# A change to a kernel

A Trainium2 kernel in raw Bass. Each change is traced through the code before it is run; then its result is given, and at the end why.

## The inputs

From the reference program:

~~~python
kernel_name = 'mk_audio_tower_d1_tok_audfeat1024_r4_93ba7c'
~~~

The reference program's inputs, by name, type and shape:

~~~text
x: float32 [32, 375, 256]
L0_tok_conv_w: float32 [256, 256, 2]
L0_tok_conv_b: float32 [256]
L0_tok_ln_gamma: float32 [256]
L0_tok_ln_beta: float32 [256]
L0_attn_W_q: float32 [256, 256]
L0_attn_W_k: float32 [256, 256]
L0_attn_W_v: float32 [256, 256]
L0_attn_W_o: float32 [256, 256]
L0_attn_W_down_kv: float32 [256, 64]
L0_attn_W_up_k: float32 [64, 256]
L0_attn_W_up_v: float32 [64, 256]
L0_ffn_gate_w: float32 [16, 256]
L0_ffn_Wg: float32 [16, 1024, 256]
L0_ffn_Wu: float32 [16, 1024, 256]
L0_ffn_Wd: float32 [16, 256, 1024]
L0_ffn_Sg: float32 [512, 256]
L0_ffn_Su: float32 [512, 256]
L0_ffn_Sd: float32 [256, 512]
~~~

## The kernel

This version passes the check below. Parts that the changes do not touch are left out, as marked.

~~~python
import numpy as np
import concourse.bass as bass
from concourse import mybir
from contextlib import ExitStack
F32, F16, I32 = mybir.dt.float32, mybir.dt.float16, mybir.dt.int32
ALU = mybir.AluOpType
ACT = mybir.ActivationFunctionType
AX = mybir.AxisListType
B, S, D = 32, 188, 256
HT = S // 2
TILES = 2 * B
T = B * S
NH, HD = 16, 16
E, CAP = 16, 2 * T // 16
FF, SF = 4 * D, 2 * D
DL = 64
ROW = D + E
WSCALE = 64.0
HSCALE = 4.0
EPS = 1e-5
RING = 4
CH = T // 8
NJ = CH // HT
SLOT_A, SLOT_B = 24, 32
SLOT_TILES = 6
GROUP = 4
CHUNK = 2 * S
C_ID, C_ONES, C_LOW, C_DECAY = 0, 128, 256, 384
C_MASK = C_DECAY + 2 * S
C_TOK = C_MASK + 1
C_BIT = C_TOK + 2 * 64
C_EPS = C_BIT + 32
C_IOTA = C_EPS + 1
C_ALL = C_IOTA + 32
W_CONV, W_Q, W_K, W_V, W_O = 0, 1024, 2048, 3072, 3584
W_GATE = 4608
W_SG = W_GATE + 2 * E
W_SU, W_SD = W_SG + 2 * SF, W_SG + 4 * SF
W_ALL = W_SD + 4 * D
class Chain:
    def __init__(self, eng, sem):
        self.eng, self.sem, self.base, self.n = eng, sem, 0, 0
    def link(self, ins):
        self.mark(ins)
        self.wait()
    def mark(self, ins):
        ins.then_inc(self.sem, 1)
        self.n += 1
    def wait(self):
        self.eng.wait_ge(self.sem, self.base + self.n)
    def enter(self, i, per):
        self.start, self.per, self.n = self.base + self.n, per, 0
        self.base = self.start + i * per
    def leave(self, trips):
        assert self.n == self.per, (self.n, self.per)
        self.base, self.n = self.start + trips * self.per, 0
def build(nc, x_t, conv_w, conv_b, gamma, beta, wq, wk_t, wv_t, wo, w_down, w_up_k, w_up_v, gate, s_g, s_u, s_d,
          e_g, e_u, e_d, const, out):
    xtab = nc.dram_tensor("token_table", (T, ROW), F32)
    sctab = nc.dram_tensor("score_table", (E, T), F32)
    ctx = ExitStack()
    with ctx:
        def sb(name, shape, dt=F32):
            return ctx.enter_context(nc.sbuf_tensor(name, shape, dt))
        def sem(name):
            return ctx.enter_context(nc.semaphore(name))
        bank = [ctx.enter_context(nc.psum_tensor(f"bank{i}", [128, 512], F32)) for i in range(8)]
        C = sb("constants", [128, C_ALL])
        ident = C[:, C_ID:C_ID + 128]
        H = sb("hidden", [128, TILES, D])
        MV = sb("mean_var", [128, TILES, 2])
        RSTD = sb("rstd", [128, TILES, 1])
        WH = sb("weights_hi", [128, W_ALL], F16)
        WL = sb("weights_lo", [128, W_ALL], F16)
        ARENA = sb("arena", [128, 25000])
        class Place:
            def __init__(self, at=0):
                self.at = at
            def __call__(self, cols, dt=F32):
                words = cols if dt in (F32, I32) else (cols + 1) // 2
                v = ARENA[:, self.at:self.at + words]
                self.at += words
                assert self.at <= 25000, self.at
                return v if dt == F32 else v.bitcast(dt)
        at0 = Place()
        WS = at0(W_ALL)
        WKT, WVT = at0(512), at0(512)
        WDN, WUK, WUV = at0(128), at0(512), at0(256)
        M1 = at0(256)
        BIAS, GAM, BET = at0(D), at0(D), at0(D)
        XS = [at0(4 * S) for _ in range(2)]
        XH = [at0(4 * S, F16) for _ in range(2)]
        XL = [at0(4 * S, F16) for _ in range(2)]
        STAT = [at0(6) for _ in range(2)]
        AGGR, MVB = at0(4).rearrange("p (t n) -> p t n", t=2), [at0(4).rearrange("p (t n) -> p t n", t=2) for _ in range(2)]
        SDB = [at0(2) for _ in range(2)]
        LN = [at0(D) for _ in range(4)]
        SD = at0(TILES)
        at2 = Place()
        XN = at2(2 * D)
        XTH, XTL = (at2(2 * S, F16) for _ in range(2))
        QH = at2(4 * S, F16)
        QX = [at2(4 * S, F16) for _ in range(2)]
        KH = [at2(4 * S, F16) for _ in range(2)]
        KL = [at2(4 * S, F16) for _ in range(2)]
        V = [at2(2 * NH * 32) for _ in range(2)]
        SC = [at2(2 * S) for _ in range(RING)]
        P = [at2(2 * S) for _ in range(RING)]
        PT = [at2(2 * S) for _ in range(RING)]
        MAX, NEG = at2(2 * NH), at2(2 * NH)
        SUMS = [at2(2 * NH) for _ in range(2)]
        RS = at2(2 * NH * 32)
        OS, ON = at2(4 * S), at2(4 * S)
        OH, OX = at2(4 * S, F16), at2(4 * S, F16)
# ... lines 115 to 117 left out
        XTOK = {"hi": at3(2 * T, F16), "lo": at3(2 * T, F16)}
        TOKH, TOKL = (v.rearrange("p (c n) -> p c n", c=2) for v in XTOK.values())
        at4 = Place(at3.at)
        ROWS = [at3(2 * GROUP * ROW) for _ in range(2)]
        LMAX, LSUM, LINV = at3(8), at3(8), at3(8)
        LEXP = at3(8 * E)
        SD2 = at3(TILES)
        SCT = [at3(2 * GROUP * HT) for _ in range(2)]
        SC8 = at4(CH)
        HIT = at4(CH)
        BITI, THR, CAND, GAIN, COUNT = at4(32, I32), at4(1, I32), at4(1, I32), at4(1, I32), at4(1)
        search_end = at4.at
        SGEL, SHF = [at4(CHUNK) for _ in range(2)], [at4(CHUNK) for _ in range(RING)]
        SHH = [at4(4 * CHUNK, F16) for _ in range(2)]
        SHL = [at4(4 * CHUNK, F16) for _ in range(2)]
        SOUT = [at4(4 * D) for _ in range(2)]
        at5 = Place()
        QE = 4
        QC = QE * 64
        BO = [at5(SLOT_B * QC, F16) for _ in range(2)]
        assert at5.at <= at4.at
        at5 = Place(search_end)
        ONE, EQ, RANK = at5(CH), at5(CH), at5(CH)
        CGT, CEQ, NEED, LASTC, OFF = at5(1), at5(1), at5(1), at5(1), at5(1)
        SLF = at5(8 * 128)
        SLI, SAI = at5(8 * 128, I32), at5(8 * 128, I32)
        A16, B16, TH16, TL16 = (at5(8 * 128, F16) for _ in range(4))
        I32T, ILOW = at5(E * SLOT_A), at5(E * SLOT_A)
        HW = H[:, :, :].rearrange("p t n -> p (t n)")
        AO = [HW[:, i * 24 * QC:(i + 1) * 24 * QC].bitcast(F16) for i in range(2)]
        IDX = sb("slot_tokens", [128, E, SLOT_TILES], I32)
        WEH = [HW[:, i * 3072:(i + 1) * 3072].bitcast(F16) for i in range(2)]
        WEL = [HW[:, 6144 + i * 3072:6144 + (i + 1) * 3072].bitcast(F16) for i in range(2)]
        EO = [HW[:, 12288 + i * 1536:12288 + (i + 1) * 1536] for i in range(2)]
        at6 = Place()
        WST = at6(3 * 2048)
        XG = [at6(SLOT_TILES * ROW) for _ in range(2)]
        XGH, XGL = at6(2 * CAP, F16), at6(2 * CAP, F16)
        HEH, HEL = at6(8 * CAP, F16), at6(8 * CAP, F16)
        EGEL, EHF = [at6(CHUNK) for _ in range(2)], [at6(CHUNK) for _ in range(RING)]
        IDXS = [at6(SLOT_TILES, I32) for _ in range(2)]
        WT = [at6(SLOT_TILES) for _ in range(2)]
        engines_met = sem("engines_met")
        block = ctx.enter_context(nc.Block())
        met = {}
        def meet(eng):
            eng.drain().then_inc(engines_met, 1)
            met[id(eng)] = met.get(id(eng), 0) + 5
            eng.wait_ge(engines_met, met[id(eng)])
        const_in, weights_in, fold_in = sem("const_in"), sem("weights_in"), sem("fold_in")
        summed, half_added = sem("kv_summed"), sem("half_added")
        m1_done, m1_copied, fold_done, fold_copied = sem("m1_done"), sem("m1_copied"), sem("fold_done"), sem("fold_copied")
        hi_done, lo_done = sem("w_hi_done"), sem("w_lo_done")
        x_in = [sem("x_in0"), sem("x_in1")]
        xh_ready, xl_ready = sem("xh_ready"), sem("xl_ready")
        conv_done, conv_free, dve1 = sem("conv_done"), sem("conv_free"), sem("dve1")
        sd_done, norm_done, gam_done, bet_done, stat_done = (
            sem("sd_done"), sem("norm_done"), sem("gamma_done"), sem("beta_done"), sem("stat_done"))
        stats_ready = sem("stats_ready")
        dve_ln, sd2_done, rstd_done = sem("dve_ln"), sem("sd2_done"), sem("rstd_done")
        def split3(hi_a, lo_a, hi_b, lo_b):
            return ((hi_a, hi_b), (lo_a, hi_b), (hi_a, lo_b))
        scaled, exp_done, transposed, pv_done = sem("scaled+2"), sem("exp_done+4"), sem("transposed+4"), sem("pv_done+4")
        s_done = sem("scores_done")
        pt_ready = [sem("pt_even+1"), sem("pt_odd+1")]
        dve2 = sem("dve2")
        os_ready, rs_ready, rt_done2, on_ready, oh_ready, ox_ready, y_done, y_added = (
            sem(n) for n in ("os_ready", "rs_ready", "rs_turned", "on_ready", "oh_ready", "ox_ready", "y_done", "y_added"))
        xn_ready, xt_done, xth_ready, xtl_ready = (sem(n) for n in ("xn_ready", "xt_done", "xth_ready", "xtl_ready"))
        q_done, qh_ready, ql_ready = (sem(n) for n in ("q_done", "qh_ready", "ql_ready"))
        k_done, kh_ready, kl_ready, v_done, v_ready = (
            sem(n) for n in ("k_done", "kh_ready", "kl_ready", "v_done", "v_ready"))
        SBK, TBK, WBK, OBK = bank[0:2], bank[2:4], bank[4:6], bank[6:8]
        T_LAG, V_LAG = 3, 5
        def behind(s, lag, first):
            back, h = (1, s - lag + NH) if s < lag else (0, s - lag)
            return None if first and back else (back, h)
        def batches(eng, body):
            body(0, 0, True, False)
            with eng.Fori(0, B // 2 - 1) as i:
                body(2 * i + 1, 1, False, False)
                body(2 * i + 2, 0, False, False)
            body(B - 1, 1, False, True)
        def conv_batches(eng, body):
            body(0, 0, 0)
            body(1, 1, 1)
            with eng.Fori(1, B // 2) as i:
                body(2 * i, 0, 2)
                body(2 * i + 1, 1, 2)
        def hsplit(ap):
            return ap.rearrange("p (t n) -> p t n", t=2)
        row_ready, rt_done, rth_ready, rtl_ready = sem("row_ready"), sem("rt_done"), sem("rth_ready"), sem("rtl_ready+2")
        lg_done, lmax_done, lsub_done, lexp_done = sem("lg_done"), sem("lmax_done"), sem("lsub_done"), sem("lexp_done")
        lsum_done, score_ready, sct_done, sct_ready = sem("lsum_done"), sem("score_ready"), sem("sct_done"), sem("sct_ready")
        rstd2_in, rstd2_done = sem("sd_of_h1"), sem("rstd_of_h1")
        table_out = [sem("table_out0+32"), sem("table_out1+32")]
        sc8_in, gu_done, gel_ready, hf_ready, hh_ready, hl_ready = (
            sem(n) for n in ("sc8_in", "gu_done", "gel_ready", "hf_ready+2", "hh_ready", "hl_ready+4"))
        down_done, sh_added = sem("down_done"), sem("sh_added+2")
        sh_out = [sem("sh_out0+16"), sem("sh_out1+16")]
        search, count_ready, total_done = sem("search"), sem("count_ready"), sem("total_done")
        slots, gt_total, offs_done, slot_t_done, hot_ready, hot_used, hot_lo = (
            sem(n) for n in ("slots", "gt_total", "offs_done", "slot_t_done", "hot_ready", "hot_used", "hot_lo"))
        idx_done, idx_moved, ones_ready = sem("idx_done"), sem("idx_moved"), sem("ones_ready")
        w_in = [sem(f"w_in{i}") for i in range(3)]
        wh_ready = [sem(f"wh_ready{i}") for i in range(3)]
        wl_ready = [sem(f"wl_ready{i}") for i in range(3)]
        idx_ready, xg_in, xg_set = sem("idx_ready"), [sem("xg_in0"), sem("xg_in1")], sem("xg_set")
        xgt_done, xgh_ready, xgl_ready = sem("xgt_done"), sem("xgh_ready"), sem("xgl_ready+2")
        egu_done, egel_ready, ehf_ready, ehh_ready, ehl_ready = (
            sem(n) for n in ("egu_done", "egel_ready", "ehf_ready+2", "ehh_ready", "ehl_ready+4"))
        edown_done, eo_ready, scattered, wt_ready = sem("edown_done"), sem("eo_ready+2"), sem("scattered"), sem("wt_ready")
        ROWS3 = [v.rearrange("p (t n) -> p t n", n=ROW) for v in ROWS]
        GB = 8
        KS = T // CHUNK
        def pairs(eng, n, body):
            with eng.Fori(0, n // 2) as i:
                body(2 * i, 0)
                body(2 * i + 1, 1)
        def experts_loop(eng, body):
            body(0, 0, True, False)
            with eng.Fori(0, E // 2 - 1) as i:
                body(2 * i + 1, 1, False, False)
                body(2 * i + 2, 0, False, False)
            body(E - 1, 1, False, True)
        def slot_rows(m):
            return 128 if m < SLOT_TILES - 1 else CAP - 128 * (SLOT_TILES - 1)
        def token_columns(k):
            return bass.ts(k, CHUNK)
        passed = sem("waits_passed")
        def hold(eng):
            eng.sem_inc(passed, 1)
        @block.sync
        def _(sp):
# ... lines 252 to 265 left out
            sp.dma_start(XS[1], x_t[1, :, :]).then_inc(x_in[1], 16)
            with sp.Fori(1, B // 2) as i:
                for par in range(2):
                    sp.wait_ge(xl_ready, 2 * i + par - 1)
# ... lines 270 to 272 left out
            def group(g, par):
                sp.wait_ge(score_ready, g + 1)
                hold(sp)
                sp.dma_start(xtab[bass.ts(g, 2 * GROUP * HT), :].rearrange("(t p) n -> p t n", p=HT), ROWS3[par][0:HT, :, :]).then_inc(table_out[par], 16)
                sp.wait_ge(sct_ready, g + 1)
                hold(sp)
                sp.dma_start(sctab[:, bass.ts(g, 2 * GROUP * HT)], SCT[par][0:E, :]).then_inc(table_out[par], 16)
            pairs(sp, GB, group)
            for par in range(2):
                sp.wait_ge(table_out[par], 32 * (GB // 2 + 1))
            meet(sp)
            sp.dma_start(SC8, sctab[:, :].rearrange("e (c n) -> (e c) n", c=8)).then_inc(sc8_in, 16)
            def chunk(k, par):
                sp.wait_ge(sh_added, 2 * k + 4)
                hold(sp)
                sp.dma_start(out[bass.ts(k, CHUNK), :].rearrange("(t p) n -> p t n", p=HT),
                             SOUT[par][0:HT, :].rearrange("p (t n) -> p t n", t=4)).then_inc(sh_out[par], 16)
            pairs(sp, KS, chunk)
            for par in range(2):
                sp.wait_ge(sh_out[par], 16 * (KS // 2 + 1))
            meet(sp)
            meet(sp)
            def load(e, i):
                src = (e_g, e_u, e_d)[i]
                sp.dma_start(WST[:, i * 2048:(i + 1) * 2048], src[e, :, :]).then_inc(w_in[i], 16)
            for i in range(3):
                load(0, i)
            with sp.Fori(1, E) as e:
                for i in range(3):
                    sp.wait_ge(wl_ready[i], e)
                    hold(sp)
                    load(e, i)
            meet(sp)
        @block.gpsimd
        def _(pool):
            def add_beta(b, par):
                for qt in range(2):
                    pool.wait_ge(gam_done, 2 * b + qt + 1)
                    nc.gpsimd.tensor_tensor(H[0:HT, bass.ds(2 * b + qt, 1), :].rearrange("p t n -> p (t n)"), LN[2 * par + qt][0:HT, :], BET[0:HT, :], ALU.add).then_inc(bet_done, 1)
            def conv_batch(b, par, age):
                pool.wait_ge(xh_ready, b + 1)
                nc.gpsimd.tensor_tensor(XL[par], XS[par], XH[par], ALU.subtract).then_inc(xl_ready, 1)
                if age >= 1:
                    add_beta(b - 1, 1 - par)
            conv_batches(pool, conv_batch)
            add_beta(B - 1, 1)
            meet(pool)
            meet(pool)
            meet(pool)
            def low_hidden(dst, f, hi, ready_in, count, ready):
                pool.wait_ge(ready_in, count)
                nc.gpsimd.tensor_tensor(dst, f, hi, ALU.subtract).then_inc(ready, 1)
            def chunk(k, par):
                for m in range(4):
                    c = slice(m * CHUNK, (m + 1) * CHUNK)
                    low_hidden(SHL[par][:, c], SHF[m], SHH[par][:, c], hh_ready, 4 * k + m + 1, hl_ready)
            pool.sem_inc(hl_ready, RING)
            pairs(pool, KS, chunk)
            meet(pool)
            nc.gpsimd.memset(ONE, 1.0).then_inc(ones_ready, 1)
            meet(pool)
            pool.sem_inc(ehl_ready, RING)
            for par in range(2):
                nc.gpsimd.memset(XG[par], 0.0).then_inc(xg_set, 1)
            pool.wait_ge(xg_set, 2)
            def list_slots(e, par):
                hold(pool)
                nc.gpsimd.tensor_copy(IDXS[par], IDX[:, e, :]).then_inc(idx_ready, 1)
                pool.wait_ge(idx_ready, e + 1)
                hold(pool)
            def gather(par, m):
                n = slot_rows(m)
                nc.gpsimd.indirect_dma_start(
                    XG[par][0:n, m * ROW:(m + 1) * ROW], None, xtab[:, :],
                    bass.IndirectOffsetOnAxis(ap=IDXS[par][0:n, m:m + 1], axis=0)).then_inc(xg_in[par], 16)
            def scatter(e, par, m):
                n = slot_rows(m)
                pool.wait_ge(eo_ready, 6 * e + m + 3)
                hold(pool)
                nc.gpsimd.indirect_dma_start(
                    out[:, :], bass.IndirectOffsetOnAxis(ap=IDXS[par][0:n, m:m + 1], axis=0),
                    EO[par][0:n, m * D:(m + 1) * D], None, compute_op=ALU.add).then_inc(scattered, 16)
            def expert(e, par, first, last):
                for n in range(2):
                    for m in range(8):
                        s = 8 * n + m
                        if 1 <= s <= SLOT_TILES and not first:
                            scatter(e - 1, 1 - par, s - 1)
                        if not last:
                            if s == 8:
                                if not first:
                                    pool.wait_ge(scattered, 96 * e)
                                list_slots(e + 1, 1 - par)
                            if 8 <= s < 8 + SLOT_TILES:
                                gather(1 - par, s - 8)
                        c = slice(m * CAP + n * CHUNK, m * CAP + (n + 1) * CHUNK)
                        low_hidden(HEL[:, c], EHF[s % RING], HEH[:, c], ehh_ready, 16 * e + s + 1, ehl_ready)
            list_slots(0, 0)
            for m in range(SLOT_TILES):
                gather(0, m)
            experts_loop(pool, expert)
            pool.wait_ge(scattered, 96 * (E - 1))
            for m in range(SLOT_TILES):
                scatter(E - 1, 1, m)
            pool.wait_ge(scattered, 96 * E)
            meet(pool)
        @block.scalar
        def _(act):
            def copy(dst, src, scale=1.0):
                return nc.scalar.activation(dst, src, ACT.Copy, scale=scale)
            act.sem_inc(exp_done, RING)
            act.sem_inc(pt_ready[0], 1)
            act.wait_ge(m1_done, 1)
            copy(M1[0:DL, :], bank[0][0:DL, 0:256]).then_inc(m1_copied, 1)
            for i in range(3):
                act.wait_ge(fold_done, i + 1)
                copy(WS[:, W_K + 512 * i:W_K + 512 * (i + 1)], bank[2 + i][:, :]).then_inc(fold_copied, 1)
            act.wait_ge(weights_in, 16 * 10)
            act.wait_ge(half_added, 4)
            act.wait_ge(fold_copied, 3)
            copy(WH[:, :], WS, WSCALE).then_inc(hi_done, 1)
            def conv_batch(b, par, age):
                act.wait_ge(x_in[par], 8 * b + 16 - 8 * par)
                act.wait_ge(conv_done, 2 * b + 2)
                copy(XH[par], XS[par]).then_inc(xh_ready, 1)
                if age >= 1:
                    deviation(b - 1, 1 - par)
            def deviation(b, par):
                act.wait_ge(stats_ready, b + 1)
                nc.scalar.activation(SDB[par][0:HT, :], MVB[par][0:HT, :, 1], ACT.Sqrt, bias=C[0:HT, C_EPS:C_EPS + 1]).then_inc(sd_done, 1)
            conv_batches(act, conv_batch)
            deviation(B - 1, 1)
            act.wait_ge(rstd_done, 1)
            nc.scalar.activation(SD[0:HT, :], MV[0:HT, :, 1], ACT.Sqrt, bias=C[0:HT, C_EPS:C_EPS + 1]).then_inc(sd2_done, 1)
            meet(act)
            def project_halves(b, par, stage):
                if stage == "x":
                    act.wait_ge(xt_done, b + 1)
                    copy(XTH, WBK[1][:, 0:2 * S]).then_inc(xth_ready, 1)
                elif stage[0] == "q":
                    i = int(stage[1])
                    act.wait_ge(q_done, 2 * b + i + 1)
                    copy(QH[:, i * 2 * S:(i + 1) * 2 * S], WBK[1 - i][:, 0:2 * S]).then_inc(qh_ready, 1)
                elif stage[0] == "k":
                    i = int(stage[1])
                    act.wait_ge(k_done, 2 * b + i + 1)
                    copy(KH[par][:, i * 2 * S:(i + 1) * 2 * S], WBK[1 - i][:, 0:2 * S]).then_inc(kh_ready, 1)
                else:
                    act.wait_ge(v_done, b + 1)
                    for kt in range(2):
                        src = WBK[1][0:HT, kt * D:(kt + 1) * D].rearrange("p (h d) -> p h d", d=HD)
                        dst = hsplit(V[par][0:HT, :])[:, kt, :].rearrange("p (h r d) -> p h r d", r=2, d=HD)
                        last = copy(dst, src.unsqueeze(2).broadcast_to((HT, NH, 2, HD)), 1.0 / WSCALE)
                    last.then_inc(v_ready, 1)
            def out_half(b, stage):
                if stage == "s":
                    act.wait_ge(pv_done, NH * (b + 1) + RING)
                    for i in range(2):
                        last = copy(OS[:, i * 2 * S:(i + 1) * 2 * S], OBK[i][:, 0:2 * S])
                    last.then_inc(os_ready, 1)
                else:
                    act.wait_ge(on_ready, b + 1)
                    copy(OH, ON).then_inc(oh_ready, 1)
            def evacuate(n, s, first):
                at = behind(s, T_LAG, first)
                if at and at[1] % 2 == 0:
                    act.wait_ge(transposed, n + s - T_LAG + RING + 1)
                    act.wait_ge(pv_done, n + s - T_LAG + 1)
                    copy(PT[at[1] % RING][0:HT, :], TBK[0][0:HT, 0:2 * S]).then_inc(pt_ready[0], 1)
            def batch(b, par, first, last):
                n = b * NH
                for s in range(NH):
                    if s == V_LAG and not first:
                        out_half(b - 1, "s")
                    if s == 6 and not first:
                        out_half(b - 1, "h")
                    if not last:
                        for at, stage in ((8, "x"), (11, "q0"), (12, "q1"), (13, "k0"), (14, "k1")):
                            if s == at:
# ... lines 452 to 459 left out
                    ins.then_inc(exp_done, 1)
                    if not last and s == NH - 1:
                        project_halves(b + 1, 1 - par, "v")
            for stage in ("x", "q0", "q1", "k0", "k1", "v"):
# ... lines 464 to 471 left out
            def group(g, par):
                for j in range(GROUP):
                    act.wait_ge(rt_done, GROUP * g + j + 1)
                    hold(act)
                    copy(TOKH[:, :, bass.ts(GROUP * g + j, S)], WBK[j % 2][:, 0:2 * S].rearrange("p (c n) -> p c n", c=2)).then_inc(rth_ready, 1)
                act.wait_ge(lsub_done, g + 1)
                nc.scalar.activation(LEXP[0:HT, :], LEXP[0:HT, :], ACT.Exp, scale=1.0 / WSCALE).then_inc(lexp_done, 1)
                act.wait_ge(sct_done, g + 1)
                act.wait_ge(table_out[par], 16 * g + 32 - 16 * par)
                for i in range(2):
                    last = copy(SCT[par][0:E, i * 376:(i + 1) * 376], bank[6 + i][0:E, 0:376])
                last.then_inc(sct_ready, 1)
            pairs(act, GB, group)
            meet(act)
            def chunk(k, par):
                for m in range(5):
                    if m < 4:
                        act.wait_ge(gu_done, 4 * k + m + 1)
                        act.wait_ge(hf_ready, 4 * k + m + 1)
                        nc.scalar.activation(SGEL[m % 2], bank[2 * (m % 2)][:, 0:CHUNK], ACT.Gelu, scale=1.0 / WSCALE).then_inc(gel_ready, 1)
                    if m > 0:
                        act.wait_ge(hf_ready, 4 * k + m + 2)
                        copy(SHH[par][:, (m - 1) * CHUNK:m * CHUNK], SHF[m - 1]).then_inc(hh_ready, 1)
# ... lines 495 to 497 left out
            def high_weights(e, i, par):
                act.wait_ge(w_in[i], 16 * e + 16)
                c = slice(i * 2048, (i + 1) * 2048)
                copy(WEH[par][:, c], WST[:, c], WSCALE).then_inc(wh_ready[i], 1)
            def high_tokens(e):
                for i in range(4):
                    act.wait_ge(xgt_done, 4 * e + i + 1)
                    c, t0, n = i % 2, 512 * (i // 2), (512, CAP - 512)[i // 2]
                    copy(XGH[:, c * CAP + t0:c * CAP + t0 + n], bank[6 + c][:, 0:n]).then_inc(xgh_ready, 1)
            def expert(e, par, first, last):
                for s in range(17):
# ... lines 509 to 512 left out
                    if s > 0:
                        n, m = (s - 1) // 8, (s - 1) % 8
                        act.wait_ge(ehf_ready, 16 * e + s + 2)
                        copy(HEH[:, m * CAP + n * CHUNK:m * CAP + (n + 1) * CHUNK], EHF[(s - 1) % RING]).then_inc(ehh_ready, 1)
                    if s in (3, 7, 11) and not last:
                        high_weights(e + 1, (s - 3) // 4, 1 - par)
                if not last:
                    high_tokens(e + 1)
            for i in range(3):
# ... lines 522 to 526 left out
        def _(dve):
# ... lines 528 to 540 left out
            def stats(chain, b, keep):
                hold(dve)
                for qt in range(2):
                    chain.mark(nc.vector.bn_stats(STAT[qt][0:HT, :], H[0:HT, 2 * b + qt, :]))
                chain.wait()
                hold(dve)
                for qt in range(2):
                    ins = nc.vector.bn_aggr(keep[0:HT, qt, :], STAT[qt][0:HT, :])
                    chain.mark(ins)
                chain.wait()
            def conv_out(b, par):
                for qt in range(2):
                    dve.wait_ge(conv_done, 2 * b + qt + 5)
                    conv_chain.mark(nc.vector.scalar_tensor_tensor(
                        H[0:HT, 2 * b + qt, :], bank[2 * par + qt][0:HT, 0:D], 1.0 / WSCALE, BIAS[0:HT, :], ALU.mult, ALU.add))
                conv_chain.wait()
                dve.sem_inc(conv_free, 1)
                stats(conv_chain, b, MVB[par])
                dve.sem_inc(stats_ready, 1)
            def normalize(b, par):
                dve.wait_ge(sd_done, b + 1)
                ln_chain.link(nc.vector.reciprocal(SDB[par][0:HT, :], SDB[par][0:HT, :]))
                for qt in range(2):
                    ln_chain.mark(nc.vector.tensor_scalar(LN[2 * par + qt][0:HT, :], H[0:HT, 2 * b + qt, :], MVB[par][0:HT, qt, 0:1],
                                                          SDB[par][0:HT, qt:qt + 1], ALU.subtract, ALU.mult))
                ln_chain.wait()
                for qt in range(2):
                    nc.vector.tensor_tensor(LN[2 * par + qt][0:HT, :], LN[2 * par + qt][0:HT, :], GAM[0:HT, :], ALU.mult).then_inc(gam_done, 1)
            def stats_of_normal(b, par):
                dve.wait_ge(bet_done, 2 * b + 2)
                stats(ln_chain, b, AGGR)
                ln_chain.link(nc.vector.tensor_copy(MV[0:HT, bass.ts(b, 2), :] if not isinstance(b, int) else MV[0:HT, 2 * b:2 * b + 2, :], AGGR[0:HT, :, :]))
            def conv_batch(b, par, age):
                conv_out(b, par)
                if age >= 1:
                    normalize(b - 1, 1 - par)
                if age >= 2:
                    stats_of_normal(b - 2, par)
            conv_batch(0, 0, 0)
            conv_batch(1, 1, 1)
            with dve.Fori(0, B // 2 - 1) as i:
                conv_chain.enter(i, 12)
                ln_chain.enter(i, 16)
                conv_batch(2 * i + 2, 0, 2)
                conv_batch(2 * i + 3, 1, 2)
            conv_chain.leave(B // 2 - 1)
            ln_chain.leave(B // 2 - 1)
# ... lines 588 to 594 left out
            def x_norm(b):
                for qt in range(2):
                    t = 2 * b + qt
                    last = nc.vector.tensor_scalar(XN[0:HT, qt * D:(qt + 1) * D], H[0:HT, t, :], MV[0:HT, t, 0:1],
                                                   RSTD[0:HT, t, :], ALU.subtract, ALU.mult)
                last.then_inc(xn_ready, 1)
            def low(dst, src, hi, hi_ready, count, ready):
                dve.wait_ge(hi_ready, count)
                nc.vector.tensor_tensor(dst, src, hi, ALU.subtract).then_inc(ready, 1)
            def project_halves(b, par, stage):
# ... lines 605 to 608 left out
                elif stage[0] == "q":
                    i = int(stage[1])
                    c = slice(i * 2 * S, (i + 1) * 2 * S)
                    dve.wait_ge(qh_ready, 2 * b + i + 1)
                    nc.vector.scalar_tensor_tensor(QX[par][:, c], QH[:, c], C[:, C_MASK:C_MASK + 1], WBK[1 - i][:, 0:2 * S],
                                                   ALU.mult, ALU.add).then_inc(ql_ready, 1)
                else:
                    i = int(stage[1])
                    c = slice(i * 2 * S, (i + 1) * 2 * S)
                    low(KL[par][:, c], WBK[1 - i][:, 0:2 * S], KH[par][:, c], kh_ready, 2 * b + i + 1, kl_ready)
            def out_half(b, par, stage):
# ... lines 620 to 625 left out
                elif stage == "n":
# ... lines 627 to 631 left out
                    last.then_inc(on_ready, 1)
                else:
                    dve.wait_ge(oh_ready, b + 1)
                    nc.vector.scalar_tensor_tensor(OX, OH, C[:, C_MASK:C_MASK + 1], ON, ALU.mult, ALU.add).then_inc(ox_ready, 1)
            def add_out(b):
                dve.wait_ge(y_done, b + 1)
                both = H[0:HT, bass.ts(b, 2), :].rearrange("p t n -> p (t n)")
                nc.vector.scalar_tensor_tensor(both, WBK[0][0:HT, 0:2 * D], 1.0 / WSCALE, both, ALU.mult, ALU.add).then_inc(y_added, 1)
                dve.wait_ge(y_added, b + 1)
                hold(dve)
                for qt in range(2):
                    nc.vector.bn_stats(STAT2[qt][0:HT, :], H[0:HT, 2 * b + qt, :]).then_inc(dve2, 1)
                dve.wait_ge(dve2, 5 * b + 2)
                hold(dve)
                for qt in range(2):
                    nc.vector.bn_aggr(AGGR2[0:HT, 2 * qt:2 * qt + 2], STAT2[qt][0:HT, :]).then_inc(dve2, 1)
                dve.wait_ge(dve2, 5 * b + 4)
                nc.vector.tensor_copy(MV[0:HT, bass.ts(b, 2), :], hsplit(AGGR2[0:HT, :])).then_inc(dve2, 1)
            head_max = sem("head_max")
            inv_done = sem("inv_done")
            def evacuate(n, s, first):
                at = behind(s, T_LAG, first)
                if at and at[1] % 2 == 1:
                    dve.wait_ge(transposed, n + s - T_LAG + RING + 1)
                    dve.wait_ge(pv_done, n + s - T_LAG + 1)
                    nc.vector.tensor_copy(PT[at[1] % RING][0:HT, :], TBK[1][0:HT, 0:2 * S]).then_inc(pt_ready[1], 1)
            def batch(b, par, first, last):
                n = b * NH
                for s in range(NH):
                    dve.wait_ge(s_done, n + s + 1)
                    dve.wait_ge(exp_done, n + s + 1)
                    hold(dve)
                    for qt in range(2):
                        nc.vector.tensor_tensor_reduce(
# ... lines 666 to 670 left out
                    evacuate(n, s, first)
                    if not first:
                        for at, stage in ((1, "r"), (5, "n"), (7, "x")):
                            if s == at:
                                out_half(b - 1, 1 - par, stage)
                        if s == 10:
                            add_out(b - 1)
                    if not last:
                        for at, stage in ((3, "n"), (8, "x"), (11, "q0"), (12, "q1"), (13, "k0"), (14, "k1")):
                            if s == at:
# ... lines 681 to 696 left out
            def group(g, par):
                dve.wait_ge(table_out[par], 16 * g + 32 - 16 * par)
                hold(dve)
                for j in range(GROUP):
                    for qt in range(2):
# ... lines 702 to 705 left out
                for j in range(GROUP):
                    dve.wait_ge(rth_ready, GROUP * g + j + 1)
                    at = bass.ts(GROUP * g + j, S)
                    nc.vector.tensor_tensor(TOKL[:, :, at], WBK[j % 2][:, 0:2 * S].rearrange("p (c n) -> p c n", c=2),
                                            TOKH[:, :, at], ALU.subtract).then_inc(rtl_ready, 1)
# ... lines 711 to 713 left out
                def spread(v):
                    return v[0:HT, :].unsqueeze(2).broadcast_to((HT, 8, E))
# ... lines 716 to 733 left out
            dve.wait_ge(sc8_in, 16)
            def count(it):
                find.link(nc.vector.tensor_tensor(CAND, THR, BITI[:, bass.ds(it, 1)], ALU.bitwise_or))
                nc.vector.tensor_scalar(HIT, SC8, CAND.bitcast(F32), None, ALU.is_ge, ALU.add, accum_out=COUNT).then_inc(count_ready, 1)
            def decide(it):
                dve.wait_ge(total_done, it + 1)
                find.link(nc.vector.tensor_scalar(GAIN, bank[7][:, 0:1], float(CAP), C[:, bass.ds(C_BIT + it, 1)], ALU.is_ge, ALU.mult))
                find.link(nc.vector.tensor_tensor(THR, THR, GAIN, ALU.bitwise_or))
            def down_out(k, par, i):
                dve.wait_ge(down_done, 2 * k + i + 1)
                if i == 0:
                    dve.wait_ge(sh_out[par], 8 * k + 16 - 8 * par)
                nc.vector.scalar_tensor_tensor(
                    SOUT[par][0:HT, i * 2 * D:(i + 1) * 2 * D], bank[4 + i][0:HT, :], 1.0 / (WSCALE * HSCALE),
                    H[0:HT, bass.ts(2 * k + i, 2), :].rearrange("p t n -> p (t n)"), ALU.mult, ALU.add).then_inc(sh_added, 1)
            def chunk(k, par, first):
                for m in range(4):
                    if m % 2 == 0:
                        count(2 * k + m // 2)
                    dve.wait_ge(gel_ready, 4 * k + m + 1)
                    dve.wait_ge(hl_ready, 4 * k + m + 1)
                    nc.vector.scalar_tensor_tensor(SHF[m], bank[2 * (m % 2) + 1][:, 0:CHUNK], HSCALE / WSCALE, SGEL[m % 2],
                                                   ALU.mult, ALU.mult).then_inc(hf_ready, 1)
                    if m % 2 == 1:
                        decide(2 * k + m // 2)
                    if m >= 2 and not first:
                        down_out(k - 1, 1 - par, m - 2)
            chunk(0, 0, True)
            with dve.Fori(0, KS // 2 - 1) as i2:
                find.enter(i2, 12)
                chunk(2 * i2 + 1, 1, False)
# ... lines 765 to 801 left out
            def quarter(v, q):
                return v[0:HT, :].rearrange("p (j w) -> p j w", j=NJ)[:, :, q * 8 * QE:(q + 1) * 8 * QE]
# ... lines 804 to 821 left out
            for i in range(4):
                src = I32T[0:SLOT_B, :].rearrange("p (e m i) -> p e m i", e=E, i=4)
                step.mark(nc.vector.tensor_copy(IDX[32 * i:32 * i + 32, :, :], src[:, :, :, i]))
            meet(dve)
            dve.sem_inc(xgl_ready, 2)
            dve.sem_inc(ehf_ready, 2)
            dve.sem_inc(eo_ready, 2)
            def low_weights(e, i, par):
                dve.wait_ge(wh_ready[i], e + 1)
                c = slice(i * 2048, (i + 1) * 2048)
                nc.vector.scalar_tensor_tensor(WEL[par][:, c], WST[:, c], WSCALE, WEH[par][:, c],
                                               ALU.mult, ALU.subtract).then_inc(wl_ready[i], 1)
            def low_tokens(e, par, steps):
                for i in steps:
                    dve.wait_ge(xgh_ready, 4 * e + i + 1)
                    c, t0, n = i % 2, 512 * (i // 2), (512, CAP - 512)[i // 2]
                    w = slice(c * CAP + t0, c * CAP + t0 + n)
                    nc.vector.tensor_tensor(XGL[:, w], bank[6 + c][:, 0:n], XGH[:, w], ALU.subtract).then_inc(xgl_ready, 1)
                if 3 not in steps:
                    return
                rows = XG[par].rearrange("p (m n) -> p m n", n=ROW)[:, :, bass.ds(D + e, 1)]
                nc.vector.tensor_scalar(WT[par].unsqueeze(2), rows, 1.0 / (WSCALE * HSCALE), None, ALU.mult).then_inc(wt_ready, 1)
            def expert(e, par, first, last):
                for s in range(16):
                    dve.wait_ge(egel_ready, 16 * e + s + 1)
                    dve.wait_ge(ehl_ready, 16 * e + s + 1)
                    nc.vector.scalar_tensor_tensor(EHF[s % RING], bank[2 * (s % 2) + 1][:, 0:CHUNK], HSCALE / WSCALE, EGEL[s % 2],
                                                   ALU.mult, ALU.mult).then_inc(ehf_ready, 1)
                    if s in (5, 9, 13) and not last:
                        low_weights(e + 1, (s - 5) // 4, 1 - par)
                if not last:
                    low_tokens(e + 1, 1 - par, (0, 1))
                dve.wait_ge(wt_ready, e + 1)
                for m in range(SLOT_TILES):
                    n = slot_rows(m)
                    dve.wait_ge(edown_done, 6 * e + m + 1)
                    nc.vector.tensor_scalar(EO[par][0:n, m * D:(m + 1) * D], bank[4 + m % 2][0:n, 0:D], WT[par][0:n, m:m + 1],
                                            None, ALU.mult).then_inc(eo_ready, 1)
                    if m == 1 and not last:
                        low_tokens(e + 1, 1 - par, (2, 3))
            for i in range(3):
# ... lines 863 to 867 left out
        def _(pe):
# ... lines 869 to 881 left out
            pe.wait_ge(lo_done, 1)
            with pe.Fori(0, B // 2) as i:
                for par in range(2):
                    pe.wait_ge(xl_ready, 2 * i + par + 1)
# ... lines 886 to 896 left out
            def project(b, par, stage, first):
                if stage == "x":
                    pe.wait_ge(xn_ready, b + 1)
                    if not first:
                        pe.wait_ge(on_ready, b - 1)
                    for c in range(2):
# ... lines 903 to 906 left out
                elif stage[0] in "qk":
                    if stage == "q0":
                        pe.wait_ge(xtl_ready, b + 1)
                    if stage == "q1":
                        if not first:
                            pe.wait_ge(y_added, b - 1)
                    w0, done, read = (W_Q, q_done, None) if stage[0] == "q" else (W_K, k_done, ql_ready)
                    for g in (0, 1) if stage[1] == "0" else (2, 3):
                        if read is not None and g % 2 == 0:
                            pe.wait_ge(read, 2 * b + g // 2 + 1)
                        n = 0
# ... lines 918 to 923 left out
                        if g % 2 == 1:
                            last.then_inc(done, 1)
                else:
                    if stage == "v0":
                        pe.wait_ge(kl_ready, 2 * b + 1)
                    for kt in (int(stage[1]),):
                        n = 0
                        for c in range(2):
# ... lines 932 to 938 left out
            def out_turn(b):
                pe.wait_ge(rs_ready, b + 1)
                pe.wait_ge(v_ready, b + 1)
                for g in range(4):
                    for qt in range(2):
                        last = nc.tensor.transpose(WBK[g // 2][:, (g % 2) * S + qt * HT:(g % 2) * S + (qt + 1) * HT],
                                                   RS[0:HT, (qt * NH + 4 * g) * 32:(qt * NH + 4 * g + 4) * 32], ident[0:HT, 0:HT])
                    if g % 2 == 1:
                        last.then_inc(rt_done2, 1)
            def out_project(b):
                pe.wait_ge(ox_ready, b + 1)
                for qt in range(2):
                    for g in range(4):
                        w = slice(W_O + g * D, W_O + (g + 1) * D)
                        x = slice(g * S + qt * HT, g * S + (qt + 1) * HT)
                        for i, w_ in enumerate((WH[:, w], WL[:, w])):
                            last = mm(WBK[0][0:HT, qt * D:(qt + 1) * D], OX[:, x], w_, start=g + i == 0, stop=g + i == 4)
                last.then_inc(y_done, 1)
            def turn(b, n, s, first):
                at = behind(s, T_LAG, first)
                if at:
                    back, h = at
                    pe.wait_ge(exp_done, n + s - T_LAG + RING + 1)
                    pe.wait_ge(pt_ready[h % 2], 8 * (b - back) + h // 2 + 1)
                    for kt in range(2):
                        for qt in range(2):
                            last = nc.tensor.transpose(TBK[h % 2][0:HT, kt * S + qt * HT:kt * S + (qt + 1) * HT],
                                                       P[h % RING][0:HT, qt * S + kt * HT:qt * S + (kt + 1) * HT], ident[0:HT, 0:HT])
                    last.then_inc(transposed, 1)
            def weigh(b, par, n, s, first):
                at = behind(s, V_LAG, first)
                if at:
                    back, h = at
                    if h == 0:
                        if not first:
                            pe.wait_ge(os_ready, b)
                        pe.wait_ge(v_ready, b + 1)
# ... lines 976 to 982 left out
            def batch(b, par, first, last_):
                n = b * NH
                for s in range(NH):
# ... lines 986 to 997 left out
                    weigh(b, par, n, s, first)
                    if not first:
                        if s == 3:
                            out_turn(b - 1)
                        if s == 9:
                            out_project(b - 1)
                    if not last_:
                        for at, stage in ((7, "x"), (10, "q0"), (11, "q1"), (12, "k0"), (13, "k1"), (14, "v0"), (15, "v1")):
                            if s == at:
# ... lines 1007 to 1017 left out
            def logits(b, j, par):
                pe.wait_ge(rtl_ready, b + 3)
                hold(pe)
                for qt in range(2):
                    at = bass.ds(b * S + qt * HT, HT)
                    n = 0
                    for c in range(2):
                        w = slice(W_GATE + c * E, W_GATE + (c + 1) * E)
                        for a, w_ in split3(TOKH[:, c, at], TOKL[:, c, at], WH[:, w], WL[:, w]):
                            last = mm(bank[2 + par][0:HT, (2 * j + qt) * E:(2 * j + qt + 1) * E], a, w_, start=n == 0, stop=n == 5)
                            n += 1
                return last
# ... lines 1030 to 1063 left out
            def chunk(k, par, first):
                for m in range(4):
# ... lines 1066 to 1078 left out
                    if m == 1 and not first:
                        down(k - 1, 1 - par)
            def chunk_pairs(eng, body):
                body(0, 0, True)
                with eng.Fori(0, KS // 2 - 1) as i:
                    body(2 * i + 1, 1, False)
                    body(2 * i + 2, 0, False)
                body(KS - 1, 1, False)
# ... lines 1087 to 1115 left out
            def token_transposes(e, par, steps):
                if 0 in steps:
                    pe.wait_ge(xg_in[par], 48 * e + 96 - 48 * par)
                    pe.wait_ge(xg_set, 2)
                for i in steps:
                    c, m0, tiles = i % 2, 4 * (i // 2), (4, 2)[i // 2]
                    pe.wait_ge(xgl_ready, 4 * e + i + 1)
                    for m in range(m0, m0 + tiles):
                        n = slot_rows(m)
                        last = nc.tensor.transpose(bank[6 + c][:, (m - m0) * 128:(m - m0) * 128 + n],
                                                   XG[par][0:n, m * ROW + c * 128:m * ROW + (c + 1) * 128], ident[0:n, 0:n])
                    last.then_inc(xgt_done, 1)
# ... lines 1128 to 1184 left out
def kernel(x, L0_tok_conv_w, L0_tok_conv_b, L0_tok_ln_gamma, L0_tok_ln_beta, L0_attn_W_q, L0_attn_W_k, L0_attn_W_v,
# ... lines 1186 to 1191 left out
    def twice(w):
        return np.repeat(a(w).reshape(-1, NH, 1, HD), 2, axis=2).reshape(-1, 2 * D)
    def experts(w, n):
        w = a(w)
        return w.reshape(E, w.shape[1], n, 128).transpose(0, 3, 2, 1).reshape(E, 128, n * w.shape[1])
# ... lines 1197 to 1206 left out
    args = {k: nc.dram_tensor(k, v.shape, mybir.dt.from_np(v.dtype), kind="ExternalInput").ap() for k, v in data.items()}
    out = nc.dram_tensor("out", (T, D), F32, kind="ExternalOutput").ap()
# ... lines 1209 to 1212 left out
~~~

## The check

Each version is built for the chip and then run in the instruction-level simulator with its race detector on. The run must end, and the outputs must be finite and agree with the reference within bounds. A version can fail by a data race, a semaphore race, a deadlock, NaN or inf, wrong values, a read of memory that it has not written, or a refusal by the build. The simulator fills memory that was never written with NaN and refuses most reads of bytes that still belong to an earlier tile. The race detector takes semaphore waits and drains, with what follows from them, as order. Queue order serves between TensorE's matmuls and transposes, except in the row-tile case below; on another engine it does not order a compute instruction's write after an earlier compute instruction's read, whatever the distance. It also counts as data races, when nothing orders them, two engines on one PSUM bank and 32-partition quadrant, reads included; two matmuls from different row tiles of one tiling mode into one bank and quadrant; and two Pool instructions in which different Q7 cores both read or both write the same 16 partitions, the cores being counted from each operand's start partition. A wait on an engine's compute instruction covers its earlier compute instructions. Most reads of SBUF or PSUM bytes last written under another tensor's name are refused, padding included.

## Change 1, to the kernel above

~~~diff
--- before.py
+++ after.py
@@ -155,7 +155,7 @@
         XGH, XGL = at6(2 * CAP, F16), at6(2 * CAP, F16)
         HEH, HEL = at6(8 * CAP, F16), at6(8 * CAP, F16)
         EGEL, EHF = [at6(CHUNK) for _ in range(2)], [at6(CHUNK) for _ in range(RING)]
-        IDXS = [at6(SLOT_TILES, I32) for _ in range(2)]
+        IDXG, IDXS = [at6(SLOT_TILES, I32) for _ in range(2)], [at6(SLOT_TILES, I32) for _ in range(2)]
         WT = [at6(SLOT_TILES) for _ in range(2)]
         engines_met = sem("engines_met")
         block = ctx.enter_context(nc.Block())
@@ -201,9 +201,11 @@
         def conv_batches(eng, body):
             body(0, 0, 0)
             body(1, 1, 1)
-            with eng.Fori(1, B // 2) as i:
+            with eng.Fori(1, B // 2 - 1) as i:
                 body(2 * i, 0, 2)
                 body(2 * i + 1, 1, 2)
+            body(B - 2, 0, 2)
+            body(B - 1, 1, 2)
         def hsplit(ap):
             return ap.rearrange("p (t n) -> p t n", t=2)
         row_ready, rt_done, rth_ready, rtl_ready = sem("row_ready"), sem("rt_done"), sem("rth_ready"), sem("rtl_ready+2")
@@ -309,11 +311,15 @@
                 for qt in range(2):
                     pool.wait_ge(gam_done, 2 * b + qt + 1)
                     nc.gpsimd.tensor_tensor(H[0:HT, bass.ds(2 * b + qt, 1), :].rearrange("p t n -> p (t n)"), LN[2 * par + qt][0:HT, :], BET[0:HT, :], ALU.add).then_inc(bet_done, 1)
-            def conv_batch(b, par, age):
+            def low_input(b, par):
                 pool.wait_ge(xh_ready, b + 1)
                 nc.gpsimd.tensor_tensor(XL[par], XS[par], XH[par], ALU.subtract).then_inc(xl_ready, 1)
+            def conv_batch(b, par, age):
+                if not isinstance(b, int) or b < B - 1:
+                    low_input(b + 1, 1 - par)
                 if age >= 1:
                     add_beta(b - 1, 1 - par)
+            low_input(0, 0)
             conv_batches(pool, conv_batch)
             add_beta(B - 1, 1)
             meet(pool)
@@ -335,16 +341,15 @@
             for par in range(2):
                 nc.gpsimd.memset(XG[par], 0.0).then_inc(xg_set, 1)
             pool.wait_ge(xg_set, 2)
-            def list_slots(e, par):
-                hold(pool)
-                nc.gpsimd.tensor_copy(IDXS[par], IDX[:, e, :]).then_inc(idx_ready, 1)
-                pool.wait_ge(idx_ready, e + 1)
+            def list_slots(place, e, par, count):
+                nc.gpsimd.tensor_copy(place[par], IDX[:, e, :]).then_inc(idx_ready, 1)
+                pool.wait_ge(idx_ready, count)
                 hold(pool)
             def gather(par, m):
                 n = slot_rows(m)
                 nc.gpsimd.indirect_dma_start(
                     XG[par][0:n, m * ROW:(m + 1) * ROW], None, xtab[:, :],
-                    bass.IndirectOffsetOnAxis(ap=IDXS[par][0:n, m:m + 1], axis=0)).then_inc(xg_in[par], 16)
+                    bass.IndirectOffsetOnAxis(ap=IDXG[par][0:n, m:m + 1], axis=0)).then_inc(xg_in[par], 16)
             def scatter(e, par, m):
                 n = slot_rows(m)
                 pool.wait_ge(eo_ready, 6 * e + m + 3)
@@ -356,22 +361,25 @@
                 for n in range(2):
                     for m in range(8):
                         s = 8 * n + m
-                        if 1 <= s <= SLOT_TILES and not first:
-                            scatter(e - 1, 1 - par, s - 1)
                         if not last:
-                            if s == 8:
-                                if not first:
-                                    pool.wait_ge(scattered, 96 * e)
-                                list_slots(e + 1, 1 - par)
-                            if 8 <= s < 8 + SLOT_TILES:
-                                gather(1 - par, s - 8)
+                            if s == 0:
+                                list_slots(IDXG, e + 1, 1 - par, 2 * e + 2)
+                            if s < SLOT_TILES:
+                                gather(1 - par, s)
+                        if not first:
+                            if s == SLOT_TILES:
+                                list_slots(IDXS, e - 1, 1 - par, 2 * e + 1 + (not last))
+                            if SLOT_TILES <= s < 2 * SLOT_TILES:
+                                scatter(e - 1, 1 - par, s - SLOT_TILES)
+                            if s == 15:
+                                pool.wait_ge(scattered, 96 * e)
                         c = slice(m * CAP + n * CHUNK, m * CAP + (n + 1) * CHUNK)
                         low_hidden(HEL[:, c], EHF[s % RING], HEH[:, c], ehh_ready, 16 * e + s + 1, ehl_ready)
-            list_slots(0, 0)
+            list_slots(IDXG, 0, 0, 1)
             for m in range(SLOT_TILES):
                 gather(0, m)
             experts_loop(pool, expert)
-            pool.wait_ge(scattered, 96 * (E - 1))
+            list_slots(IDXS, E - 1, 1, 2 * E)
             for m in range(SLOT_TILES):
                 scatter(E - 1, 1, m)
             pool.wait_ge(scattered, 96 * E)
@@ -391,17 +399,19 @@
             act.wait_ge(half_added, 4)
             act.wait_ge(fold_copied, 3)
             copy(WH[:, :], WS, WSCALE).then_inc(hi_done, 1)
-            def conv_batch(b, par, age):
+            def high_input(b, par):
                 act.wait_ge(x_in[par], 8 * b + 16 - 8 * par)
                 act.wait_ge(conv_done, 2 * b + 2)
                 copy(XH[par], XS[par]).then_inc(xh_ready, 1)
-                if age >= 1:
-                    deviation(b - 1, 1 - par)
+            def conv_batch(b, par, age):
+                if not isinstance(b, int) or b < B - 1:
+                    high_input(b + 1, 1 - par)
+                deviation(b, par)
             def deviation(b, par):
                 act.wait_ge(stats_ready, b + 1)
                 nc.scalar.activation(SDB[par][0:HT, :], MVB[par][0:HT, :, 1], ACT.Sqrt, bias=C[0:HT, C_EPS:C_EPS + 1]).then_inc(sd_done, 1)
+            high_input(0, 0)
             conv_batches(act, conv_batch)
-            deviation(B - 1, 1)
             act.wait_ge(rstd_done, 1)
             nc.scalar.activation(SD[0:HT, :], MV[0:HT, :, 1], ACT.Sqrt, bias=C[0:HT, C_EPS:C_EPS + 1]).then_inc(sd2_done, 1)
             meet(act)
~~~

### Trace

1. Hunks in order.
 - `IDXG` is added beside `IDXS`, two copies each, in the `at6` arena.
 - `conv_batches` peels batches B-2 and B-1 out of its `Fori`. It is used by Pool and ScalarE.
 - Pool conv: `low_input(b + 1)` now comes ahead of `add_beta(b - 1)`. Touches XS, XH, XL, `xh_ready`, `xl_ready`, `gam_done`, `bet_done`.
 - `list_slots(place, e, par, count)`: the first `hold` goes and the wait value becomes a parameter. Semaphore `idx_ready`.
 - `gather` reads `IDXG`.
 - Pool `expert`: gathers move to s 0..5, the `IDXS` copy to s 6, scatters to s 6..11, and the `scattered` wait to s 15.
 - The calls before and after the loop get counts 1 and 2 * E.
 - ScalarE conv: `high_input` is split off, and `deviation(b, par)` is inside the body.

2. Space. `CAP = 2 * 6016 // 16 = 752`, `ROW = 272`. WST 6144, XG 2*1632 = 3264, XGH/XGL 1504, HEH/HEL 6016, EGEL 752, EHF 1504, the index copies 24, WT 12. The total is 19220 words, under 25000. `WT` moves 12 words, and all its users go through the name.

3. ScalarE conv order. Before: hi(0), hi(1), dev(0), hi(2), dev(1), ..., hi(31), dev(30), dev(31). After: hi(0), then body(0) = hi(1), dev(0); body(1) = hi(2), dev(1). The loop, i = 1..14, covers b = 2..29; body(30) = hi(31), dev(30); body(31) = dev(31), because `b < B - 1` is false. The stream is identical. The `x_in` value for b = 2 is 8*2+16 = 32 on par 0, two loads of that buffer. Parities: `high_input(b + 1, 1 - par)` gives batch 31 par 1. Nothing changes here.

4. Pool conv order. Now: low(0), low(1), low(2), beta(0), low(3), beta(1), ..., low(31), beta(29), beta(30), beta(31). Could the later beta close a cycle? VectorE's `stats_of_normal(b-2)` waits for `bet_done` 2b-2, which is beta(b-2). Pool issues that after low(b), which needs `xh_ready` b+1. hi(b) needs `conv_done` 2b+2. VectorE waits `2 * b + qt + 5` for batch b, so the counter starts four ahead and hi(b) needs convolutions only through b-2. It also follows dev(b-2), which needs `conv_out(b-2)`. All of that precedes `stats_of_normal(b-2)` on VectorE, so there is no cycle.

5. Is LN overwritten while a late beta reads it? `normalize(b)` writes the LN pair of batch b-2. VectorE runs it in `conv_batch(b+1)`, after `stats_of_normal(b-2)` waited for both betas of b-2. XL[par] for batch b is written after `xh_ready` b+1, hence after convolution b-2. An XS reload waits for `xl_ready` b-1, which is low(b-2). These are closed.

6. Gather placement. Expert e, s = 0, writes XG[1-par], last holding expert e-1. Its readers are PE's transposes and VectorE's WT `tensor_scalar`, in VectorE's `expert(e-2)`. Pool has by then passed `ehh_ready` 16*(e-1)+16 from expert e-1. That copy waited on `ehf_ready` increments of VectorE instructions later than the WT read; a wait on them covers the earlier ones. The transposes lie behind `xgt_done`, ScalarE's XGH copy and VectorE's `low_tokens`. For e = 0, XG[1] has only its memset, closed by `pool.wait_ge(xg_set, 2)`. `xg_in` waits are 96 for experts 0 and 1 and 192 for expert 2, matching six DMAs of 16 each.

7. Index copies. IDXG[1-par] at expert e was last read by the gathers of e-1, whose completion PE waited for before expert e-1's tokens; the chain of step 6 covers it. IDXS[1-par] at expert e, s = 6, was last read by the scatters of e-3, covered by `pool.wait_ge(scattered, 96 * (e-2))` at s = 15 of expert e-2. IDX is written by VectorE before a `meet`. Each `tensor_copy` to a place is followed by a wait before its DMAs, as the Trainium skill's "GPSIMD Engine Reference" asks: a Pool instruction reading another core's output needs a wait on the producer's semaphore. The values of that wait remain.

8. `idx_ready` by hand. Only `list_slots` increments it in the printed lines, once per call. The old wait `e + 1` was met by its own copy with no head start: expert 0's call was the first increment and waited for 1.
 - Before the loop: `list_slots(IDXG, 0, 0, 1)`, value 1, wait 1. Passes.
 - Expert 0, first: s = 0 copies IDXG for expert 1; value 2, wait 2*0+2 = 2. Passes. No IDXS copy, since `not first` is false.
 - Expert 1, the loop's first body: s = 0 copies IDXG for expert 2; value 3. The wait is 2*1+2 = 4.

9. Can another increment supply the fourth? The next one is the IDXS copy of expert 1 at s = 6, `2 * e + 1 + (not last)` = 4. It stands behind this wait in the same Pool stream, so it cannot issue. General count: before expert e >= 1 there have been 2e increments, so the IDXG copy is number 2e+1 and the IDXS copy number 2e+2. The latter's formula fits, as do expert 15's 31 and the closing 2 * E = 32. Only the IDXG value is one too high for every e from 1 to 14. The left-out parts of other engines' experts show no use of `idx_ready`, and the old exact counts leave no room for a head start.

10. What follows the stall. Pool never reaches low_hidden for expert 1, so `ehl_ready` stays at 4 + 16 = 20. VectorE in expert 1 waits for 16+s+1: s = 3 needs 20 and passes, s = 4 needs 21 and stops. ScalarE, PE and SP stop behind it, and no engine reaches the last `meet`.

11. Weighing. The convolution reordering, the buffer reuse and the space all close. The `idx_ready` wait for 4 with the value at 3 is unconditional on every schedule, and nothing met earlier in expert 0 is faulty. The forecast is that the run stops with Pool waiting in expert 1.

Verdict before the run: it deadlocks (chance of passing: 3 in 100).

### Result

The version deadlocked.

~~~text
DeadlockException: Deadlock detected!
simulate(): machine quiescent with 31 timeline(s) still parked — deadlock:
  core 0 I-1851: parked on SemWait { wait: SyncWait { sync_type: semaphore, id: 213, ant_name: Some("ehf_ready+2"), wait_mode: sem_ge_reg, wait_value: None, wait_reg: Some("Activation_tmp_1848") }, receive_overhead_ns: 8 }
  core 0 I-197: parked on SemWait { wait: SyncWait { sync_type: semaphore, id: 201, ant_name: Some("wl_ready0"), wait_mode: sem_ge_reg, wait_value: None, wait_reg: Some("SP_SP___fori_191_i_snap_194") }, receive_overhead_ns: 0 }
  core 0 I-462: parked on SemWait { wait: SyncWait { sync_type: semaphore, id: 204, ant_name: Some("idx_ready"), wait_mode: sem_ge_reg, wait_value: None, wait_reg: Some("Pool_tmp_459") }, receive_overhead_ns: 8 }
  core 0 I-4757: parked on SemWait { wait: SyncWait { sync_type: semaphore, id: 215, ant_name: Some("ehl_ready+4"), wait_mode: sem_ge_reg, wait_value: None, wait_reg: Some("DVE_tmp_4753") }, receive_overhead_ns: 7 }
  core 0 I-9326: parked on SemWait { wait: SyncWait { sync_type: semaphore, id: 213, ant_name: Some("ehf_ready+2"), wait_mode: sem_ge_reg, wait_value: None, wait_reg: Some("PE_tmp_9323") }, receive_overhead_ns: 29 }
[cut]
~~~

## Trying a fix

Steps 8 and 9 found this: Pool's I-462 is parked on `idx_ready` in expert 1, where `2 * e + 2` asks for 4 at 3; the `ehl_ready+4`, `ehf_ready+2` and `wl_ready0` waits follow. The repair must ask for 2 when `first`, otherwise `2 * e + 1`.

~~~diff
--- before.py
+++ after.py
@@ -364,5 +364,5 @@
                         if not last:
                             if s == 0:
-                                list_slots(IDXG, e + 1, 1 - par, 2 * e + 2)
+                                list_slots(IDXG, e + 1, 1 - par, 2 * e + (2 if first else 1))
                             if s < SLOT_TILES:
                                 gather(1 - par, s)
~~~

Waits now match increments: 1 before the loop, 2 in expert 0, then 2e+1 and 2e+2 for experts 1 to 14, 31 in expert 15 and 32 at the close. The early gathers still follow the last reads of `XG` through `ehh_ready`, and scatters free `IDXS` and `EO` through the wait at s = 15. A race in these later experts, hidden by the stall, is the remaining risk, and a small one. Chance of passing: 90 in 100.

The patched version passed the check.

The pass confirms that the patched counts let Pool run through every expert in the simulator; the patched version was not run on a chip. The patch cures the fault and gives nothing up: gathers still come at s 0 to 5, scatters at 6 to 11. The try's word that the `ehf_ready+2` waits follow is in part a guess, since TensorE's wait stands in left-out lines. The other hunks were run only together, not one by one.

## Why change 1 failed

The deciding rule comes from the code: an exact wait names the number of its own increment, and a number that only a later increment in the same stream can supply is never reached. Before the change `list_slots` ran once per expert, so `e + 1` was that number.

A chip would hang too (not run). The Trainium skill's "Debugging Trainium Hangs" names unsatisfiable semaphore waits as a cause of hangs.

The trace in hindsight. Steps 8 and 9 decided it, and their counts hold. Step 10's values also hold: `ehl_ready` at 20 and VectorE stopping at s = 4 on 21, which fits the message's wait by VectorE.

Step 9 speaks for left-out lines when it says they "show no use of `idx_ready`"; the deadlock and the pass of the patched version agree with it. That pass also reports no fault in the convolution reordering and buffer reuse of steps 3 to 7 in the simulator; for the chip that is not run. Step 6 places VectorE's read of `XG` in `expert(e-2)`, which does not hold for e = 1: there is no such call, and the `low_tokens` of expert 0 must come ahead of `expert(0)`, in left-out lines.

To carry over. When a change makes one semaphore count two kinds of instruction and the first or last trip skips one kind, write out the increments for the first three trips and the last one, and compare each wait with the number of its own increment.
